# Moving the bf16 high-part casts of the K and Q splits from ScalarE to GpSimd, with a longer max lead, an earlier V prologue and one fewer flush per step

A Trainium2 kernel in raw Bass, reviewed for correctness before it was run.

## The reference

~~~python
import numpy as np
import jax
import jax.numpy as jnp
def _softmax(x, axis=-1):
    return jax.nn.softmax(x, axis=axis)
def _gelu(x):
    return jax.nn.gelu(x, approximate=True)
def _silu(x):
    return jax.nn.silu(x)
def _sigmoid(x):
    return jax.nn.sigmoid(x)
def _layernorm(x, axis=-1, eps=1e-05):
    m = jnp.mean(x, axis=axis, keepdims=True)
    v = jnp.var(x, axis=axis, keepdims=True)
    return (x - m) / jnp.sqrt(v + eps)
def _scatter_add(tgt, idx, src, axis=0):
    return tgt.at[idx].add(src)
def _segment_sum(src, seg, n):
    return jax.ops.segment_sum(src, seg, n)
kernel_name = 'mk_xattn_seq_d2_seqx_r8_492f7a'
def setup_inputs(seed: int=0):
    np.random.seed(seed)
    _w = jnp.asarray
    def _rec_inputs():
        import jax
        import jax.numpy as jnp
        _rk = jax.random.key(seed)
        x = -0.0003929 + 0.9999 * jax.random.normal(jax.random.fold_in(_rk, 1), (4, 256, 512), jnp.float32)
        _lenS = 256 - jax.random.randint(jax.random.fold_in(_rk, 7), (4,), 0, max(1, 256 // 4) + 1, jnp.int32)
        _lenS2 = 1601 - jax.random.randint(jax.random.fold_in(_rk, 8), (4,), 0, max(1, 1601 // 4) + 1, jnp.int32)
        _ctx_4096P = jax.random.normal(jax.random.fold_in(_rk, 11), (4, 16, 512), jnp.float32)
        _ctx_4096c = jax.random.dirichlet(jax.random.fold_in(_rk, 511), 0.3 * jnp.ones((16,), jnp.float32), (4, 1601))
        _ctx_4096t = jnp.einsum('bsk,bkd->bsd', _ctx_4096c, _ctx_4096P)
        _ctx_4096t = _ctx_4096t * jax.lax.rsqrt(jnp.mean(jnp.square(_ctx_4096t)) + 1e-12) * 0.953939
        ctx_4096 = 2.81802e-05 + 1.00001 * (_ctx_4096t + 0.3 * jax.random.normal(jax.random.fold_in(_rk, 611), (4, 1601, 512), jnp.float32))
        _validS = jnp.arange(256)[None, :] < _lenS[:, None]
        _validS2 = jnp.arange(1601)[None, :] < _lenS2[:, None]
        _causal = jnp.tril(jnp.ones((256, 256), dtype=bool))
        mask_BxS2_ik0 = jnp.where(jnp.broadcast_to(_validS2[:, :], (4, 1601)), 0, 1).astype(jnp.int32)
        return (x, ctx_4096, mask_BxS2_ik0)
    x, ctx_4096, mask_BxS2_ik0 = _rec_inputs()
    def _L0_xattn_setup():
        import jax, jax.numpy as jnp
        import numpy as np
        H = 512
        NH = 32
        NKV = 8
        HD = H // NH
        R = 16
        SCALING = 32.0 / 16.0
        def _lora_linear(x, W, A, B):
            return x @ W + SCALING * (x @ A @ B)
        key = jax.random.key(seed)
        ks = jax.random.split(key, 16)
        d = {'hidden_states': jax.random.normal(ks[0], (4, 128, H), jnp.float32), 'traces': jax.random.normal(ks[1], (4, 128, H), jnp.float32), 'Wq': jax.random.normal(ks[2], (H, H), jnp.float32) * 0.02, 'Aq': jax.random.normal(ks[3], (H, R), jnp.float32) * 0.02, 'Bq': jax.random.normal(ks[4], (R, H), jnp.float32) * 0.02, 'Wk': jax.random.normal(ks[5], (H, NKV * HD), jnp.float32) * 0.02, 'Ak': jax.random.normal(ks[6], (H, R), jnp.float32) * 0.02, 'Bk': jax.random.normal(ks[7], (R, NKV * HD), jnp.float32) * 0.02, 'Wv': jax.random.normal(ks[8], (H, NKV * HD), jnp.float32) * 0.02, 'Av': jax.random.normal(ks[9], (H, R), jnp.float32) * 0.02, 'Bv': jax.random.normal(ks[10], (R, NKV * HD), jnp.float32) * 0.02, 'Wo': jax.random.normal(ks[11], (H, H), jnp.float32) * 0.02, 'Ao': jax.random.normal(ks[12], (H, R), jnp.float32) * 0.02, 'Bo': jax.random.normal(ks[13], (R, H), jnp.float32) * 0.02}
        return d
    _L0_xattn_all = _L0_xattn_setup()
    _L0_xattn_in = {k: v for k, v in _L0_xattn_all.items() if k in ('Wq', 'Aq', 'Bq', 'Wk', 'Ak', 'Bk', 'Wv', 'Av', 'Bv', 'Wo', 'Ao', 'Bo')}
    del _L0_xattn_all
    def _L1_xattn_setup():
        import jax, jax.numpy as jnp
        import numpy as np
        H = 512
        NH = 32
        HD = H // NH
        key = jax.random.key(seed)
        ks = jax.random.split(key, 12)
        B, L, V = (2, 128, 128)
        s = 1.0 / np.sqrt(H)
        return {'hidden_states': jax.random.normal(ks[0], (B, L, H), jnp.float32), 'vision_features': jax.random.normal(ks[1], (B, V, H), jnp.float32), 'attention_mask': jax.random.randint(ks[2], (B, V), 0, 2, jnp.int32), 'Wq': jax.random.normal(ks[3], (H, H), jnp.float32) * s, 'bq': jnp.zeros((H,), jnp.float32), 'Wk': jax.random.normal(ks[4], (H, H), jnp.float32) * s, 'bk': jnp.zeros((H,), jnp.float32), 'Wv': jax.random.normal(ks[5], (H, H), jnp.float32) * s, 'bv': jnp.zeros((H,), jnp.float32), 'Wo': jax.random.normal(ks[6], (H, H), jnp.float32) * s, 'bo': jnp.zeros((H,), jnp.float32), 'ln_g': jnp.ones((H,), jnp.float32), 'ln_b': jnp.zeros((H,), jnp.float32)}
    _L1_xattn_all = _L1_xattn_setup()
    _L1_xattn_in = {k: v for k, v in _L1_xattn_all.items() if k in ('Wq', 'bq', 'Wk', 'bk', 'Wv', 'bv', 'Wo', 'bo', 'ln_g', 'ln_b')}
    del _L1_xattn_all
    return {'x': x, 'ctx_4096': ctx_4096, 'mask_BxS2_ik0': mask_BxS2_ik0, 'L0_xattn_Wq': _L0_xattn_in['Wq'], 'L0_xattn_Aq': _L0_xattn_in['Aq'], 'L0_xattn_Bq': _L0_xattn_in['Bq'], 'L0_xattn_Wk': _L0_xattn_in['Wk'], 'L0_xattn_Ak': _L0_xattn_in['Ak'], 'L0_xattn_Bk': _L0_xattn_in['Bk'], 'L0_xattn_Wv': _L0_xattn_in['Wv'], 'L0_xattn_Av': _L0_xattn_in['Av'], 'L0_xattn_Bv': _L0_xattn_in['Bv'], 'L0_xattn_Wo': _L0_xattn_in['Wo'], 'L0_xattn_Ao': _L0_xattn_in['Ao'], 'L0_xattn_Bo': _L0_xattn_in['Bo'], 'L1_xattn_Wq': _L1_xattn_in['Wq'], 'L1_xattn_bq': _L1_xattn_in['bq'], 'L1_xattn_Wk': _L1_xattn_in['Wk'], 'L1_xattn_bk': _L1_xattn_in['bk'], 'L1_xattn_Wv': _L1_xattn_in['Wv'], 'L1_xattn_bv': _L1_xattn_in['bv'], 'L1_xattn_Wo': _L1_xattn_in['Wo'], 'L1_xattn_bo': _L1_xattn_in['bo'], 'L1_xattn_ln_g': _L1_xattn_in['ln_g'], 'L1_xattn_ln_b': _L1_xattn_in['ln_b']}
def reference(x, ctx_4096, mask_BxS2_ik0, L0_xattn_Wq, L0_xattn_Aq, L0_xattn_Bq, L0_xattn_Wk, L0_xattn_Ak, L0_xattn_Bk, L0_xattn_Wv, L0_xattn_Av, L0_xattn_Bv, L0_xattn_Wo, L0_xattn_Ao, L0_xattn_Bo, L1_xattn_Wq, L1_xattn_bq, L1_xattn_Wk, L1_xattn_bk, L1_xattn_Wv, L1_xattn_bv, L1_xattn_Wo, L1_xattn_bo, L1_xattn_ln_g, L1_xattn_ln_b):
    import jax
    import jax.numpy as jnp
    def _L0_xattn_ref(hidden_states, traces, Wq, Aq, Bq, Wk, Ak, Bk, Wv, Av, Bv, Wo, Ao, Bo):
        import jax, jax.numpy as jnp
        import numpy as np
        H = 512
        NH = 32
        NKV = 8
        HD = H // NH
        R = 16
        SCALING = 32.0 / 16.0
        def _lora_linear(x, W, A, B):
            return x @ W + SCALING * (x @ A @ B)
        bsz, q_len, _ = hidden_states.shape
        t_len = traces.shape[1]
        groups = NH // NKV
        q = _lora_linear(hidden_states, Wq, Aq, Bq).reshape(bsz, q_len, NH, HD)
        q = jnp.transpose(q, (0, 2, 1, 3))
        k = _lora_linear(traces, Wk, Ak, Bk).reshape(bsz, t_len, NKV, HD)
        v = _lora_linear(traces, Wv, Av, Bv).reshape(bsz, t_len, NKV, HD)
        k = jnp.transpose(k, (0, 2, 1, 3))
        v = jnp.transpose(v, (0, 2, 1, 3))
        k = jnp.repeat(k, groups, axis=1)
        v = jnp.repeat(v, groups, axis=1)
        scores = jnp.einsum('bhqd,bhtd->bhqt', q, k) / jnp.sqrt(jnp.asarray(HD, q.dtype))
        attn = jax.nn.softmax(scores, axis=-1)
        context = jnp.einsum('bhqt,bhtd->bhqd', attn, v)
        context = jnp.transpose(context, (0, 2, 1, 3)).reshape(bsz, q_len, H)
        out = _lora_linear(context, Wo, Ao, Bo)
        return hidden_states + out
    def _L1_xattn_ref(hidden_states, vision_features, attention_mask, Wq, bq, Wk, bk, Wv, bv, Wo, bo, ln_g, ln_b):
        import jax, jax.numpy as jnp
        import numpy as np
        H = 512
        NH = 32
        HD = H // NH
        B, L, _ = hidden_states.shape
        Vn = vision_features.shape[1]
        Q = (hidden_states @ Wq.T + bq).reshape(B, L, NH, HD)
        K = (vision_features @ Wk.T + bk).reshape(B, Vn, NH, HD)
        Vv = (vision_features @ Wv.T + bv).reshape(B, Vn, NH, HD)
        scores = jnp.einsum('blhd,bvhd->bhlv', Q, K) / np.sqrt(HD).astype(np.float32)
        mask = (attention_mask != 0)[:, None, None, :]
        scores = jnp.where(mask, scores, -jnp.inf)
        attn = jax.nn.softmax(scores, axis=-1)
        ctx = jnp.einsum('bhlv,bvhd->blhd', attn, Vv).reshape(B, L, H)
        attn_out = ctx @ Wo.T + bo
        x = hidden_states + attn_out
        mu = jnp.mean(x, axis=-1, keepdims=True)
        var = jnp.mean(jnp.square(x - mu), axis=-1, keepdims=True)
        return (x - mu) / jnp.sqrt(var + 1e-05) * ln_g + ln_b
    x = _L0_xattn_ref(x, ctx_4096, L0_xattn_Wq, L0_xattn_Aq, L0_xattn_Bq, L0_xattn_Wk, L0_xattn_Ak, L0_xattn_Bk, L0_xattn_Wv, L0_xattn_Av, L0_xattn_Bv, L0_xattn_Wo, L0_xattn_Ao, L0_xattn_Bo)
    x = _L1_xattn_ref(x, ctx_4096, mask_BxS2_ik0, L1_xattn_Wq, L1_xattn_bq, L1_xattn_Wk, L1_xattn_bk, L1_xattn_Wv, L1_xattn_bv, L1_xattn_Wo, L1_xattn_bo, L1_xattn_ln_g, L1_xattn_ln_b)
    return x
_drawn_inputs = setup_inputs
def setup_inputs(seed=0):
    import zlib
    import numpy as np
    out = dict(_drawn_inputs(seed))
    spreads = {'L1_xattn_bq': (0.0, 0.422),
     'L1_xattn_bk': (0.0, 0.8),
     'L1_xattn_bv': (0.0, 0.1),
     'L1_xattn_bo': (0.0, 0.1),
     'L1_xattn_ln_g': (1.0, 0.2),
     'L1_xattn_ln_b': (0.0, 0.1)}
    factors = {'L0_xattn_Wq': 8.0,
     'L0_xattn_Aq': 8.0,
     'L0_xattn_Bq': 8.0,
     'L0_xattn_Wk': 8.0,
     'L0_xattn_Ak': 8.0,
     'L0_xattn_Bk': 8.0,
     'L0_xattn_Av': 3.667,
     'L0_xattn_Bv': 3.395,
     'L0_xattn_Ao': 3.808,
     'L0_xattn_Bo': 3.964}
    for name, (base, spread) in spreads.items():
        noise = np.random.default_rng([zlib.crc32(name.encode()), seed]).standard_normal(out[name].shape)
        drawn = base * np.exp(spread * noise) if base else spread * noise
        out[name] = jnp.asarray(drawn.astype(out[name].dtype))
    for name, factor in factors.items():
        out[name] = (out[name] * factor).astype(out[name].dtype)
    return out
~~~

## The kernel before

This version passed the check below.

Parts that the change does not touch are left out, as marked.

~~~python
import concourse.bass as bass
import concourse.mybir as mybir
from concourse.alu_op_type import AluOpType as ALU
from contextlib import ExitStack
F32, BF16, I32 = mybir.dt.float32, mybir.dt.bfloat16, mybir.dt.int32
ACT = mybir.ActivationFunctionType
AX = mybir.AxisListType
class Signal:
    def __init__(self, sem):
        self.sem, self.value = sem, 0
    def next(self, by=1):
        self.value += by
        return self.value
class Queue:
    def __init__(self):
        self.steps, self.reached = [], {}
    def wait(self, mark):
        if mark is None:
            return
        signal, value = mark
        if value > self.reached.get(signal, 0):
            self.reached[signal] = value
            self.steps.append(lambda e: e.wait_ge(signal.sem, value))
    def do(self, make, signal=None, by=1):
        if signal is None:
            self.steps.append(make)
            return None
        self.steps.append(lambda e: make(e).then_inc(signal.sem, by))
        return signal, signal.next(by)
    def play(self, engine):
        for step in self.steps:
            step(engine)
def cross_attention_pair(nc, x, xT, ctxT, mask, w0, w1, out):
    B, S, H = x.shape
    T = ctxT.shape[2]
    P = 128
    HD = 16
    NH = H // HD
    NKV = w0["Wk"].shape[1] // HD
    RANK = w0["AqT"].shape[0]
    LORA = 32.0 / RANK
    KT = H // P
    QT = S // P
    GH = 4
    UB = NH // GH
    L0 = B * UB
    UNITS = 2 * L0
    TT = 124
    NT = -(-T // TT)
    CT = 4
    CW = CT * TT
    NC = -(-T // CW)
    MW = -(-T // 4)
    NM = -(-T // MW)
    QROWS = QT * 8
    ROWS = QT * GH
    CHUNKS = ROWS * NM
    KPARTS = (0, 1, 2, 0, 1, 0)
    MROW = 6 * HD
    KMAX, KEXP = MROW + 1, MROW + 3
    VW = HD + 1
    VCOLS = 8 * VW + 15
    NEG = -1.0e30
    SCALE = HD ** -0.5
    EPS = 1e-5
    LEAD = 10
    LAG = 3
    PLACES = 2 * (LAG + 1)
    def tile(i):
        return i * TT, min(TT, T - i * TT)
    ctx = ExitStack()
    with ctx:
        def sb(name, shape, dt=F32):
            return ctx.enter_context(nc.sbuf_tensor(name, shape, dt))
        def sig(name):
            return Signal(ctx.enter_context(nc.semaphore(name)))
        ctx_sb = sb("ctx_sb", [P, KT, T])
        k_flat = sb("k_flat", [KEXP, 12 * T], BF16)
        k_stack = k_flat[:, :].rearrange("p (h t) -> p h t", t=T)
        k_parts = sb("k_parts", [P, 2, 3, CW], BF16)
        full = sb("full", [P, 2, CW])
        rest = sb("rest", [P, CW])
        v_sb = sb("v_sb", [P, 2, NT, VCOLS])
        p_sb = sb("p_sb", [P, PLACES, 512])
        wq = sb("wq", [P, KT, H])
        wo = sb("wo", [P, KT, H])
        wk0 = sb("wk0", [P, KT, NKV * HD])
        wv0 = sb("wv0", [P, KT, NKV * HD])
        wk1 = sb("wk1", [P, KT, H])
        wv1 = sb("wv1", [P, KT, H])
        x_sb = sb("x_sb", [P, B * QT, H])
        xt_sb = sb("xt_sb", [P, 2, KT, S])
        q_nat = sb("q_nat", [P, 2, QT * 8, MROW], BF16)
        q_stack = sb("q_stack", [KEXP, 3, GH, S], BF16)
        m_nat = sb("m_nat", [P, 2, ROWS, 32], BF16)
        o_sb = sb("o_sb", [P, 2, S])
        att = sb("att", [P, QT, H])
        att_t = sb("att_t", [P, KT, S])
        row_bias = sb("row_bias", [P, 5, H])
        col_bias = sb("col_bias", [P, KT])
        k_dram = nc.dram_tensor("k_dram", [2, 3, P, T], BF16, kind="Internal").ap()
        ident = sb("ident", [P, P])
        ident16 = sb("ident16", [P, P], BF16)
        valid_rows = sb("valid_rows", [NT, B, TT])
        valid = sb("valid", [TT, B, NT])
        neg_row = sb("neg_row", [B, T], BF16)
        chunk_max = sb("chunk_max", [P, 2, ROWS, NM])
        neg_max = sb("neg_max", [P, 2, ROWS])
        recip = sb("recip", [P, 2, QT, GH])
        stats = sb("stats", [P, QT, 6])
        moments = sb("moments", [P, QT, 2])
        rstd = sb("rstd", [P, QT])
        lora_a = att_t[0:RANK, :, :].rearrange("p k s -> p (k s)")
        lora_b = att[0:RANK, :, :].rearrange("p q h -> p (q h)")
# ... lines 115 to 117 left out
        score_bank = [ctx.enter_context(nc.psum_tensor(f"score{i}", [P, 512], F32)) for i in range(2)]
        max_bank = [ctx.enter_context(nc.psum_tensor(f"max{i}", [P, 512], F32)) for i in range(3)]
        value_bank = ctx.enter_context(nc.psum_tensor("value", [P, 512], F32))
        work_bank = [ctx.enter_context(nc.psum_tensor(f"work{i}", [P, 512], F32)) for i in range(2)]
# ... lines 122 to 128 left out
        s_work = sig("s_work")
        s_act = sig("s_act")
        s_dve = sig("s_dve")
        s_split = sig("s_split")
        s_ones = sig("s_ones")
        s_w = {n: sig(f"s_w_{n}") for n in ("lora_a0", "lora_b0", "lora_a1", "lora_b1", "wq", "wk0", "wv0", "wo", "wk1", "wv1",
# ... lines 135 to 139 left out
        s_out = sig("s_out")
        pe, act, dve, pool, sp = Queue(), Queue(), Queue(), Queue(), Queue()
        def load(dst, src, signal):
            return sp.do(lambda e: e.dma_start(dst, src), signal, 16)
        work_free = [None, None]
        work_turn = [0]
        later = []
        filling = [False]
        def work():
# ... lines 149 to 151 left out
            for entry in [x for x in later if x[0] == n]:
                later.remove(entry)
                entry[1]()
            pe.wait(work_free[n])
            return n, work_bank[n]
        def work16():
            n, _ = work()
            return n, work_bank16[n]
        def flush():
            while later:
                later.pop(0)[1]()
        def const(make):
            mark = pool.do(make, s_const)
            pool.wait(mark)
            return mark
        const(lambda e: e.memset(ident[:, :], 0.0))
# ... lines 168 to 178 left out
        def constant_rows(g, queue, signal):
            rows = k_stack[:, 4 * g:4 * (g + 1), :]
            queue.wait((signal, signal.value))
            ones = queue.do(lambda e: e.memset(rows[MROW:KEXP, :, :], 1.0), signal)
            queue.wait(ones)
# ... lines 184 to 202 left out
        w_loaded, w_ready = {}, {}
        def load_w(name, dst, src):
            w_loaded[name] = load(dst[:, :, :], by_tile(src), s_w[name])
        lora_read = [None, None]
        lora_slot = {"k": 0, "q": 1, "v": 0, "o": 1}
# ... lines 208 to 213 left out
        def fold_lora(n):
            dst, _, name = weights[n]
            s = lora_slot[n]
            for mark in (*a_loaded[n], w_loaded[name]):
                pe.wait(mark)
                dve.wait(mark)
            for k in range(KT):
# ... lines 221 to 225 left out
                dve.wait(full_mark)
                work_free[i] = dve.do(lambda e, k=k, bank=bank: e.scalar_tensor_tensor(
                    out=dst[:, k, :], in0=bank[:, 0:widths[n]], scalar=LORA, in1=dst[:, k, :],
                    op0=ALU.mult, op1=ALU.add), s_dve)
                w_ready[name] = work_free[i]
            lora_read[s] = full_mark
        load_lora("k")
        load_w("wk0", wk0, w0["Wk"])
        load_ctx(0, 0)
        load_lora("q")
        load_w("wq", wq, w0["Wq"])
        load_xt(0)
        for c in range(1, NC):
            load_ctx(0, c)
        load_w("wv0", wv0, w0["Wv"])
        tiles_zero = dve.do(lambda e: e.memset(mask_tiles, 0), s_dve)
        sp.wait(tiles_zero)
        for b in range(B):
            load(mask_rows[b:b + 1, :], mask[b:b + 1, :], s_w["mask"])
            load(mask_tiles[0:NT - 1, b, :], mask[b, 0:(NT - 1) * TT].rearrange("(i t) -> i t", t=TT),
                 s_w["mask"])
            mask_loaded = load(mask_tiles[NT - 1:NT, b, 0:T - (NT - 1) * TT], mask[b:b + 1, (NT - 1) * TT:T],
                               s_w["mask"])
        masks = {}
        def read_mask():
            dve.wait(mask_loaded)
            masks["neg"] = dve.do(lambda e: e.tensor_scalar(neg_row[:, :], mask_rows, 0.0, NEG, ALU.is_equal,
                                                            ALU.mult), s_dve)
            masks["rows"] = dve.do(lambda e: e.tensor_scalar(valid_rows[:, :, :], mask_tiles, 0.0, None,
                                                             ALU.not_equal), s_dve)
            for n in range(PLACES):
                p_free[n] = masks["rows"]
        p_free = [None] * PLACES
        def turn_mask():
            i, bank = work()
            pe.wait(masks["rows"])
            pe.wait(ident_done)
            for b in range(B):
                mark = pe.do(lambda e, b=b: e.transpose(bank[0:TT, b * NT:(b + 1) * NT], valid_rows[:, b, :],
                                                        ident[0:NT, 0:NT]), s_work)
            dve.wait(mark)
            work_free[i] = dve.do(lambda e: e.tensor_copy(
                valid[:, :, :], bank[0:TT, 0:B * NT].rearrange("p (b i) -> p b i", b=B)), s_dve)
            return work_free[i]
        full_free = [None, None]
        split_turn = [0]
        def split(mark, bank, i, n, dst, bias, dst_free):
            s = split_turn[0] % 2
            split_turn[0] += 1
            act.wait(mark)
            act.wait(full_free[s])
            act.wait(dst_free)
            work_free[i] = act.do(lambda e: e.activation(full[:, s, 0:n], bank[:, 0:n], ACT.Identity,
                                                         bias=bias), s_act)
            act.wait(work_free[i])
            high = act.do(lambda e: e.activation(dst[:, 0, :], full[:, s, 0:n], ACT.Copy), s_act)
            pool.wait(high)
            pool.wait(dst_free)
            pool.wait((s_split, s_split.value))
            pool.do(lambda e: e.tensor_tensor(rest[:, 0:n], full[:, s, 0:n], dst[:, 0, :], ALU.subtract),
                    s_split)
            mid = pool.do(lambda e: e.tensor_tensor(dst[:, 1, :], full[:, s, 0:n], dst[:, 0, :],
                                                    ALU.subtract), s_split)
            pool.wait(mid)
            full_free[s] = pool.do(lambda e: e.tensor_tensor(dst[:, 2, :], rest[:, 0:n], dst[:, 1, :],
                                                             ALU.subtract), s_split)
            return full_free[s]
        part_turn = [0]
        k_parts_read = [None, None]
        k_dram_ready = [None, None]
        k_dram_read = [[], []]
        v_ready = [None, None]
        v_read = [None, None]
        q_nat_ready = [None, None]
        q_nat_read = [None, None]
        def product(box, lhs, rhs, m, n, k, first_waits=(), off=0):
            if k == 0:
                box["i"], box["bank"] = work()
            filling[0] = k < KT - 1
            for mark in first_waits:
                pe.wait(mark)
            bank = box["bank"]
            make = lambda e: e.matmul(bank[0:m, off:off + n], lhs, rhs, start=(k == 0), stop=(k == KT - 1))
            return pe.do(make, s_work if k == KT - 1 else None)
        def k_tasks(layer, col, group):
            w = wk1 if layer else wk0
            tasks = []
            for c in range(NC):
                lo, hi = c * CW, min(T, (c + 1) * CW)
                box = {}
                for k in range(KT):
                    def task(c=c, k=k, lo=lo, hi=hi, box=box):
                        mark = product(box, w[:, k, col * P:(col + 1) * P], ctx_sb[:, k, lo:hi], P, hi - lo, k,
                                       (ctx_loaded[c], w_loaded["wk1"] if layer else w_ready["wk0"]))
                        if k == KT - 1:
                            ctx_read[c] = mark
                            bias = col_bias[:, col:col + 1] if layer else 0.0
                            def reader():
                                if layer:
                                    act.wait(w_loaded["cols"])
                                s = part_turn[0] % 2
                                part_turn[0] += 1
                                parts = split(mark, box["bank"], box["i"], hi - lo, k_parts[:, s, :, 0:hi - lo],
                                              bias, k_parts_read[s])
                                sp.wait(parts)
                                for m in k_dram_read[group % 2]:
                                    sp.wait(m)
                                k_parts_read[s] = load(
                                    k_dram[group % 2, :, :, lo:hi].rearrange("a p t -> p a t"),
                                    k_parts[:, s, :, 0:hi - lo], s_kdw[s])
                                k_dram_ready[group % 2] = list(k_parts_read)
                            later.append((box["i"], reader))
                    tasks.append(task)
            return tasks
        def q_tasks(layer, b, pair):
            tasks = []
            box, slot, col = {}, pair % 2, pair % (UB // 2)
            for q in range(QT):
                for k in range(KT):
                    def task(q=q, k=k):
                        if q:
                            filling[0] = k < KT - 1
                            pe.wait(xt_ready[b % 2])
                        lhs, rhs = xt_sb[:, b % 2, k, q * P:(q + 1) * P], wq[:, k, col * P:(col + 1) * P]
                        if q == 0:
                            product(box, lhs, rhs, P, P, k,
                                    (xt_ready[b % 2], w_loaded["wq1"] if layer else w_ready["wq"]))
                            filling[0] = True
                            return
                        bank = box["bank"]
                        mark = pe.do(lambda e: e.matmul(bank[:, q * P:(q + 1) * P], lhs, rhs, start=(k == 0),
                                                        stop=(k == KT - 1)), s_work if k == KT - 1 else None)
                        if k == KT - 1:
                            xt_read[b % 2] = mark
                            later.append((box["i"], lambda: split_q(layer, mark, box, slot, col)))
                    tasks.append(task)
            return tasks
        def split_q(layer, mark, box, slot, col):
            s, bank = split_turn[0] % 2, box["bank"]
            split_turn[0] += 1
            dve.wait(mark)
            dve.wait(full_free[s])
            if layer:
                dve.wait(w_loaded["rows"])
                bias = row_bias[:, 4, col * P:(col + 1) * P].rearrange("p (o n) -> p o n", o=1)\
                    .broadcast_to([P, QT, P])
                make = lambda e: e.tensor_tensor(full[:, s, 0:S].rearrange("p (q n) -> p q n", q=QT),
                                                 bank[:, 0:S].rearrange("p (q n) -> p q n", q=QT), bias, ALU.add)
            else:
                make = lambda e: e.tensor_copy(full[:, s, 0:S], bank[:, 0:S])
            work_free[box["i"]] = dve.do(make, s_dve)
            one = full[:, s, 0:S].rearrange("p (n d) -> p n d", d=HD)
            left = rest[:, 0:S].rearrange("p (n d) -> p n d", d=HD)
            dst = q_nat[:, slot, :, :].rearrange("p n (r d) -> p n r d", d=HD)
            def times(v, r):
                return v.rearrange("p n (o d) -> p n o d", o=1).broadcast_to([P, QROWS, r, HD])
            act.wait(work_free[box["i"]])
            act.wait(q_nat_read[slot])
            high = act.do(lambda e: e.activation(dst[:, :, 0:3, :], times(one, 3), ACT.Copy), s_act)
            pool.wait(high)
            pool.wait((s_split, s_split.value))
            pool.do(lambda e: e.tensor_tensor(left, one, dst[:, :, 0, :], ALU.subtract), s_split)
            mid = pool.do(lambda e: e.tensor_tensor(dst[:, :, 3:5, :], times(one, 2), dst[:, :, 0:2, :],
                                                    ALU.subtract), s_split)
            pool.wait(mid)
            full_free[s] = q_nat_ready[slot] = pool.do(lambda e: e.tensor_tensor(
                dst[:, :, 5, :], left, dst[:, :, 3, :], ALU.subtract), s_split)
        def v_tasks(layer, b, col, slot, after=None):
            w = wv1 if layer else wv0
            tasks = []
            if layer:
                def ones_task():
                    pool.wait(v_read[slot])
                    pool.wait(valid_t)
                    pool.wait(v_const)
                    ones = pool.do(lambda e: e.tensor_copy(
                        v_sb[0:TT, slot, :, HD:8 * VW:VW],
                        valid[:, b, :].rearrange("p (i o) -> p i o", o=1).broadcast_to([TT, NT, 8])), s_ones)
                    v_ones[slot] = ones
                tasks.append(ones_task)
            for i in range(NT):
                t0, tn = tile(i)
                c = i // CT
                box = {}
                for k in range(KT):
                    def task(i=i, k=k, t0=t0, tn=tn, c=c, box=box):
                        mark = product(box, ctx_sb[:, k, t0:t0 + tn], w[:, k, col * P:(col + 1) * P], tn, P, k,
                                       (ctx_loaded[c], w_loaded["wv1"] if layer else w_ready["wv0"]))
                        if k == KT - 1:
                            ctx_read[c] = mark
                            def reader():
                                act.wait(mark)
                                act.wait(v_read[slot])
                                act.wait(v_const)
                                dst = v_sb[0:tn, slot, i, 0:8 * VW].rearrange("p (h e) -> p h e", e=VW)
                                src = box["bank"][0:tn, 0:P].rearrange("p (h d) -> p h d", d=HD)
                                if layer:
                                    act.wait(valid_t)
                                    make = lambda e: e.activation(dst[:, :, 0:HD], src, ACT.Copy,
                                                                  scale=valid[0:tn, b, i:i + 1])
                                else:
                                    make = lambda e: e.activation(dst[:, :, 0:HD], src, ACT.Copy)
                                work_free[box["i"]] = v_ready[slot] = act.do(make, s_act)
                            later.append((box["i"], reader))
                            if after is not None and (i % CT == CT - 1 or i == NT - 1):
                                load_ctx(after, c)
                    tasks.append(task)
            return tasks
        v_ones = [v_const, v_const]
        x_ready = [None] * (B * QT)
        def turn_x_tasks(b):
            tasks = []
            for q in range(QT):
                def task(q=q):
# ... lines 440 to 445 left out
                    def reader():
                        act.wait(mark)
                        act.wait(xt_read[b % 2])
                        work_free[i] = xt_ready[b % 2] = act.do(lambda e: e.activation(
                            xt_sb[:, b % 2, :, q * P:(q + 1) * P],
                            bank[:, :].rearrange("p (k s) -> p k s", k=KT), ACT.Copy), s_act)
                    later.append((i, reader))
                tasks.append(task)
# ... lines 454 to 488 left out
        def turn_q(u):
            i, bank16 = work16()
            s, slot = u % 3, u // 2 % 2
            pe.wait(q_nat_ready[slot])
            pe.wait(ident16_done)
            for h in range(GH):
                for q in range(QT):
                    last = h == GH - 1 and q == QT - 1
                    mark = pe.do(lambda e, h=h, q=q: e.transpose(
                        bank16[0:MROW, (h * QT + q) * P:(h * QT + q + 1) * P],
                        q_nat[:, slot, q * 8 + GH * (u % 2) + h, :], ident16[:, :]), s_work if last else None)
            q_nat_read[slot] = mark
            def reader():
                dve.wait(mark)
                for m in q_slot_read[s] or ():
                    dve.wait(m)
                work_free[i] = q_slot_ready[s] = dve.do(lambda e: e.tensor_copy(
                    q_stack[0:MROW, s, :, :].rearrange("d h q -> d (h q)"), bank16[0:MROW, :]), s_dve)
                q_unit[s] = u
# ... lines 508 to 512 left out
        def max_chunk():
# ... lines 514 to 534 left out
            if at == CHUNKS - 1:
# ... lines 536 to 541 left out
                dve.wait(m_const)
                high = dve.do(lambda e: e.tensor_copy(m_nat[:, u % 2, :, 1], neg_max[:, u % 2, :]), s_dve)
                dve.wait(high)
                low = dve.do(lambda e: e.tensor_tensor(m_nat[:, u % 2, :, 2], neg_max[:, u % 2, :],
                                                       m_nat[:, u % 2, :, 1], ALU.subtract), s_dve)
# ... lines 547 to 552 left out
        def max_rows(u, low):
# ... lines 554 to 561 left out
            def reader():
# ... lines 563 to 565 left out
                dve.wait(max_done[s])
                work_free[i] = m_slot_ready[s] = dve.do(lambda e: e.tensor_copy(
                    q_stack[MROW:KEXP, s, :, :].rearrange("d h q -> d (h q)"), bank16[MROW:KEXP, :]), s_dve)
                m_unit[s] = u
# ... lines 570 to 574 left out
        def scores(u, i, half):
# ... lines 576 to 597 left out
            if i == NT - 1 and half == 1:
                q_slot_read[s] = (mark,)
                if u >= L0 or u % 4 == 3:
                    k_slot_read[g] = (mark, )
            act.wait(mark)
            act.wait(p_free[place])
            score_free[n % 2] = act.do(lambda e: e.activation(
                p_sb[0:tn, place, :], bank[0:tn, :], ACT.Exp, scale=SCALE), s_exp)
            exp_done[u, i, half] = score_free[n % 2], place
        def values(u, i):
            t0, tn = tile(i)
            slot = (u // UB) % 2 if u < L0 else ((u - L0) // 2) % 2
            if i == 0:
                pe.wait(value_free[0])
                pe.wait(v_ready[slot])
                pe.wait(v_ones[slot])
            places = []
            for half in range(2):
# ... lines 616 to 618 left out
            for j in range(GH):
                head = u % UB if u < L0 else 4 * (u % 2) + j
                done = pe.do(lambda e, j=j, head=head: e.matmul(
                    value_bank[32 * j:32 * j + 32, 0:S], v_sb[0:tn, slot, i, head * VW:head * VW + 32],
                    p_sb[0:tn, places[j // 2], j % 2 * S:(j % 2 + 1) * S], start=(i == 0),
                    stop=(i == NT - 1)), s_value if j == GH - 1 else None)
            for place in places:
                p_free[place] = done
            if i == NT - 1:
                v_read[slot] = done
                finish(u, done)
        o_read = [None, None]
# ... lines 631 to 634 left out
        def finish(u, done):
# ... lines 636 to 641 left out
            def turn():
# ... lines 643 to 649 left out
                def reader():
# ... lines 651 to 654 left out
                    for q in range(QT):
                        m = dve.do(lambda e, q=q: e.tensor_tensor(
# ... lines 657 to 659 left out
                            ALU.mult), s_dve)
                    work_free[i] = att_ready[0] = m
                    att_unit[0] = u
                later.append((i, reader))
# ... lines 664 to 666 left out
        def out_tasks(layer, b):
# ... lines 668 to 678 left out
            for q in range(QT):
                def task(q=q):
# ... lines 681 to 687 left out
                    def reader():
                        act.wait(mark)
                        act.wait(att_t_read[0])
                        work_free[i] = att_t_ready[q] = act.do(lambda e: e.activation(
                            att_t[:, :, q * P:(q + 1) * P], bank[:, :].rearrange("p (k s) -> p k s", k=KT),
                            ACT.Copy), s_act)
                    later.append((i, reader))
                tasks.append(task)
# ... lines 696 to 710 left out
        def add(b, q, mark, box):
            row, bank = b * QT + q, box["bank"]
            dve.wait(mark)
            dve.wait(x_loaded)
            work_free[box["i"]] = x_ready[row] = dve.do(lambda e: e.tensor_tensor(
                x_sb[:, row, :], bank[:, :], x_sb[:, row, :], ALU.add), s_dve)
        slow = []
# ... lines 718 to 720 left out
        def norm(b, q, mark, box):
# ... lines 722 to 724 left out
            dve.wait(x_ready[row])
            work_free[box["i"]] = added = dve.do(lambda e: e.tensor_tensor(y, bank[:, :], y, ALU.add), s_dve)
            def biased():
                dve.wait(added)
# ... lines 729 to 740 left out
            def root():
                act.wait(norm_ready[0])
                norm_ready[0] = act.do(lambda e: e.activation(rstd[:, :], rstd[:, :], ACT.Sqrt), s_act)
            def inverse():
                dve.wait(norm_ready[0])
                norm_ready[0] = dve.do(lambda e: e.reciprocal(rstd[:, :], rstd[:, :]), s_dve)
            slow.extend((variance, root, inverse))
            for r in range(QT):
                slow.append(lambda r=r: normalise(b, r))
        norm_ready = [None] * QT
        def normalise(b, q):
            y = x_sb[:, b * QT + q, :]
            dve.wait(norm_ready[0])
            done = dve.do(lambda e: e.tensor_scalar(y, y, moments[:, q, 0:1], rstd[:, q:q + 1], ALU.subtract,
                                                    ALU.mult), s_dve)
            pool.wait(done)
            pool.wait((s_split, s_split.value))
            done = pool.do(lambda e: e.tensor_tensor(y, y, row_bias[:, 2, :], ALU.mult), s_split)
            pool.wait(done)
            done = pool.do(lambda e: e.tensor_tensor(y, y, row_bias[:, 3, :], ALU.add), s_split)
            sp.wait(done)
            load(out[b, q * P:(q + 1) * P, :], y, s_out)
        def run(tasks):
            for t in tasks:
                t()
            flush()
        fold_lora("k")
        load_lora("v")
        first_k = k_tasks(0, 0, 0)
        run(first_k[:KT])
        fold_lora("q")
        load_w("wo", wo, w0["Wo"])
        load_lora("o")
        run(q_tasks(0, 0, 0))
        constant_rows(0, dve, s_dve)
        run(first_k[KT:])
        stack(0)
        run(q_tasks(0, 0, 1))
        turn_q(0)
        turn_q(1)
        flush()
        for g in (1, 2):
            constant_rows(g, pool, s_split)
        fold_lora("v")
        read_mask()
        valid_t = turn_mask()
        load_w("wk1", wk1, w1["Wk"])
        load_w("wv1", wv1, w1["Wv"])
        x_loaded = load(x_sb[:, :, :], x.rearrange("b (q p) h -> p (b q) h", p=P), s_w["x"])
        for n, v in enumerate(("bv", "bo", "ln_g", "ln_b", "bq")):
            w_loaded["rows"] = load(row_bias[:, n, :], w1[v].rearrange("(o n) -> o n", o=1)
                                    .broadcast_to([P, H]), s_w["rows"])
        w_loaded["cols"] = load(col_bias[:, :], w1["bk"], s_w["cols"])
        v0 = v_tasks(0, 0, 0, 0)
        AHEAD = 3 * KT
        assert len(v0) <= AHEAD + CHUNKS + LEAD
        run(v0[:AHEAD])
        for n in range(CHUNKS + LEAD):
            max_chunk()
            if AHEAD + n < len(v0):
                v0[AHEAD + n]()
            turn_all(1)
        flush()
        fold_lora("o")
        flush()
        def after_value(u):
            tasks = []
            if u % UB == 0 and u > 0:
                b = u // UB - 1
                tasks += out_tasks(b // B, b % B)
            v = u + 2
            if v % 2 == 0 and L0 <= v < UNITS:
                b = (v - L0) // UB
                last = v % UB == UB - 2 and b + 1 < B
                own = v_tasks(1, b, v % UB // 2, v // 2 % 2, b + 1 if last else None)
                tasks = tasks[:1] + own[:1 + 2 * KT] + tasks[1:] + own[1 + 2 * KT:]
            return tasks
        def window(u):
            tasks = []
            if u == L0 + 1:
                def task():
                    sp.wait(wo_read[0])
                    load_w("wo1", wo, w1["Wo"])
                tasks.append(task)
            if u < L0 - UB:
                b = u // UB + 1
                at = u % UB
                vt, kt = v_tasks(0, b, 0, b % 2), k_tasks(0, 0, b)
                if at == 0:
                    for c in range(NC):
                        tasks.append(lambda c=c: load_ctx(b, c))
                    tasks.append(lambda: load_xt(b))
                if at < 3:
                    n = KT * -(-len(vt) // (3 * KT))
                    tasks += v_rest.setdefault(b, vt)[at * n:(at + 1) * n]
                elif at < 6:
                    n = KT * -(-len(kt) // (3 * KT))
                    tasks += k_rest.setdefault(b, kt)[(at - 3) * n:(at - 2) * n]
            if u == L0 - 6:
                for c in range(NC):
                    tasks.append(lambda c=c: load_ctx(0, c))
            v = u + 3
            if v % 2 == 0 and 4 <= v < UNITS:
                layer, b = v // L0, v % L0 // UB
                if layer:
                    tasks += k_tasks(1, v % UB // 2, v // 2)
                tasks += q_tasks(layer, b, v // 2)
                if v == L0 - 2:
                    def task():
                        sp.wait(xt_read[(B - 1) % 2])
                        load_w("wq1", wq, w1["Wq"])
                    tasks.append(task)
            if u + 4 >= L0 and (u + 4) % UB == 0 and u + 4 < UNITS:
                tasks += turn_x_tasks((u + 4 - L0) // UB)
            return tasks
        v_rest, k_rest = {}, {}
        waiting = []
        for u in range(UNITS):
            if u + 2 < UNITS:
                stack(u + 2)
            tasks = window(u)
            ran = 0
            base = max_turn[0]
            for i in range(NT):
                if i in (LAG, LAG + 2):
                    while filling[0]:
                        tasks[ran]()
                        ran += 1
                    if i == LAG and u + 2 < UNITS:
                        turn_q(u + 2)
                    if i == LAG + 2:
                        assert not u or att_unit[0] == u - 1
                        tasks[ran:ran] = after_value(u)
                goal = base + CHUNKS * (i + 1) // NT
                scores(u, i, 0)
                flush()
                if max_turn[0] < goal:
                    max_chunk()
                scores(u, i, 1)
                upto = max(ran, ran + (len(tasks) - ran) // (NT - i))
                mid = (ran + upto + 1) // 2
                while ran < mid:
                    tasks[ran]()
                    ran += 1
                    turn_all(step_now[0])
                if max_turn[0] < goal and max_turn[0] < UNITS * CHUNKS:
                    max_chunk()
                waiting.append((u, i))
                if len(waiting) > LAG:
                    values(*waiting.pop(0))
                while ran < upto:
                    tasks[ran]()
                    ran += 1
                    turn_all(step_now[0])
                while max_turn[0] < goal and max_turn[0] < UNITS * CHUNKS:
                    max_chunk()
                while turns and turns[0][0] < step_now[0]:
                    if filling[0]:
                        tasks[ran]()
                        ran += 1
                    turn_all(step_now[0])
                step_now[0] += 1
                flush()
                step_norm()
        while waiting:
            values(*waiting.pop(0))
        turn_all(step_now[0] + 1)
        flush()
        run(out_tasks(1, B - 1))
        while slow:
            step_norm()
        for s in s_kdw:
            sp.wait((s, s.value))
        sp.wait((s_out, s_out.value))
        block = ctx.enter_context(nc.Block())
        block.sync(lambda e: sp.play(e))
        block.tensor(lambda e: pe.play(e))
        block.scalar(lambda e: act.play(e))
        block.vector(lambda e: dve.play(e))
        block.gpsimd(lambda e: pool.play(e))
def kernel(**inputs):
    import numpy as np
    import concourse.bacc as bacc
    from concourse.bass_utils import run_bass_kernel_spmd
    a = {k: np.asarray(v) for k, v in inputs.items()}
    H = a["x"].shape[2]
# ... lines 927 to 942 left out
    t = {k: nc.dram_tensor(k, v.shape, mybir.dt.from_np(v.dtype), kind="ExternalInput").ap()
         for k, v in arrays.items()}
    out = nc.dram_tensor("out", a["x"].shape, F32, kind="ExternalOutput").ap()
# ... lines 946 to 950 left out
~~~

## The change

The change takes work off ScalarE, which also runs every softmax exponential. In `split` and `split_q` the first bf16 part is now cast by GpSimd from the SBUF copy in `full`, so all three parts come from one engine and one semaphore. The row-max pass runs 12 chunks ahead instead of 10, and one more V tile is computed before the prologue's interleaved loop. Pending bank readers are now drained once per inner step, or when their bank is taken again, rather than twice.

~~~diff
--- before.py
+++ after.py
@@ -62,9 +62,9 @@
     VCOLS = 8 * VW + 15
     NEG = -1.0e30
     SCALE = HD ** -0.5
     EPS = 1e-5
-    LEAD = 10
+    LEAD = 12
     LAG = 3
     PLACES = 2 * (LAG + 1)
     def tile(i):
         return i * TT, min(TT, T - i * TT)
@@ -273,16 +273,15 @@
             s = split_turn[0] % 2
             split_turn[0] += 1
             act.wait(mark)
             act.wait(full_free[s])
-            act.wait(dst_free)
             work_free[i] = act.do(lambda e: e.activation(full[:, s, 0:n], bank[:, 0:n], ACT.Identity,
                                                          bias=bias), s_act)
-            act.wait(work_free[i])
-            high = act.do(lambda e: e.activation(dst[:, 0, :], full[:, s, 0:n], ACT.Copy), s_act)
-            pool.wait(high)
+            pool.wait(work_free[i])
             pool.wait(dst_free)
             pool.wait((s_split, s_split.value))
+            high = pool.do(lambda e: e.tensor_copy(dst[:, 0, :], full[:, s, 0:n]), s_split)
+            pool.wait(high)
             pool.do(lambda e: e.tensor_tensor(rest[:, 0:n], full[:, s, 0:n], dst[:, 0, :], ALU.subtract),
                     s_split)
             mid = pool.do(lambda e: e.tensor_tensor(dst[:, 1, :], full[:, s, 0:n], dst[:, 0, :],
                                                     ALU.subtract), s_split)
@@ -378,13 +377,13 @@
             left = rest[:, 0:S].rearrange("p (n d) -> p n d", d=HD)
             dst = q_nat[:, slot, :, :].rearrange("p n (r d) -> p n r d", d=HD)
             def times(v, r):
                 return v.rearrange("p n (o d) -> p n o d", o=1).broadcast_to([P, QROWS, r, HD])
-            act.wait(work_free[box["i"]])
-            act.wait(q_nat_read[slot])
-            high = act.do(lambda e: e.activation(dst[:, :, 0:3, :], times(one, 3), ACT.Copy), s_act)
+            pool.wait(work_free[box["i"]])
+            pool.wait(q_nat_read[slot])
+            pool.wait((s_split, s_split.value))
+            high = pool.do(lambda e: e.tensor_copy(dst[:, :, 0:3, :], times(one, 3)), s_split)
             pool.wait(high)
-            pool.wait((s_split, s_split.value))
             pool.do(lambda e: e.tensor_tensor(left, one, dst[:, :, 0, :], ALU.subtract), s_split)
             mid = pool.do(lambda e: e.tensor_tensor(dst[:, :, 3:5, :], times(one, 2), dst[:, :, 0:2, :],
                                                     ALU.subtract), s_split)
             pool.wait(mid)
@@ -791,9 +790,9 @@
             w_loaded["rows"] = load(row_bias[:, n, :], w1[v].rearrange("(o n) -> o n", o=1)
                                     .broadcast_to([P, H]), s_w["rows"])
         w_loaded["cols"] = load(col_bias[:, :], w1["bk"], s_w["cols"])
         v0 = v_tasks(0, 0, 0, 0)
-        AHEAD = 3 * KT
+        AHEAD = 4 * KT
         assert len(v0) <= AHEAD + CHUNKS + LEAD
         run(v0[:AHEAD])
         for n in range(CHUNKS + LEAD):
             max_chunk()
@@ -872,9 +871,8 @@
                         assert not u or att_unit[0] == u - 1
                         tasks[ran:ran] = after_value(u)
                 goal = base + CHUNKS * (i + 1) // NT
                 scores(u, i, 0)
-                flush()
                 if max_turn[0] < goal:
                     max_chunk()
                 scores(u, i, 1)
                 upto = max(ran, ran + (len(tasks) - ran) // (NT - i))
~~~

## The check

The check is the build for the chip, then a run in the instruction-level simulator with its race detector on. The run must end, and the outputs must be finite and agree with the reference within bounds. The ways it can end:

A. it passes
B. a data race: two accesses to the same memory (SBUF, PSUM or DRAM) that nothing orders, a PSUM bank conflict among them
C. a semaphore race: a wait that different increments can meet, or an increment or clear that is not ordered with a wait and can change what the wait sees
D. deadlock or hang: instructions wait on each other for ever, whether the build finds the cycle, the simulator stops, or the run times out
E. NaN or inf turns up in an output or on the way
F. wrong values: finite, but they differ from the reference by more than the check allows
G. a read of memory that was never written or still holds another tile's data, or an access out of bounds
H. the build refuses the kernel: no space, an operand or instruction that the hardware rules do not allow, or a check of the builder such as low-precision accumulation
I. the chip stops the program with an error

## The review, before the run

**`split` (K parts).** ScalarE writes `full[:, s, 0:n]` after `act.wait(full_free[s])`. GpSimd reads it after `pool.wait(work_free[i])`, which is that activation's mark on `s_act`. ScalarE no longer touches `dst`, so dropping `act.wait(dst_free)` is sound. The new writer of `dst[:, 0, :]` keeps `pool.wait(dst_free)`, so the DMA reading `k_parts` has finished first.

The cast is followed by `pool.wait(high)`, so both subtractions see the new part. The third subtraction waits on `mid`. A count of `mid` on `s_split` also covers the earlier `rest` write, because only GpSimd increments `s_split`. `rest` is reused only after `pool.wait((s_split, s_split.value))`. The store waits on `parts`, the last of the four counts, so it covers the cast. Safe.

**`split_q`.** VectorE fills `full` after `dve.wait(full_free[s])`, and GpSimd waits for that mark. The reuse of `q_nat` is guarded by `pool.wait(q_nat_read[slot])`, now on the engine that writes. Pair p is produced in unit 2p-3. The slot's last reader, `turn_q(2p-3)`, was issued in unit 2p-5, so the mark is already set. PE waits on `q_nat_ready[slot]`, the last GpSimd count, which includes the copy.

**Operands.** `times(one, 3)` is [128, 16, 3, 16], the same shape as `dst[:, :, 0:3, :]`. GpSimd already ran the same broadcast form with 2 copies. `full` is in SBUF, so the Trainium skill's PSUM page, which bars GpSimd from PSUM, is respected. The cast's rounding can differ without harm, since the residual is taken from the stored part.

**Lost ScalarE waits.** The remaining ScalarE ops shown each wait for their own inputs and buffers: `p_free[place]`, `xt_read`, `v_read[slot]`, `att_t_read[0]`, `norm_ready[0]`. None needs the removed waits.

**Counts and deadlock.** There are 80 K splits and 32 Q splits. At four increments each, they add 448 to `s_split`. Every mark is created when its step is queued, and waits name only marks that exist. The in-order queues therefore follow generation order, and no cycle can form.

**`LEAD = 12`.** CHUNKS is 8*4 = 32 and NT is 13. In unit u, 20 chunks finish unit u+1, and unit u+2's first chunk comes at i = 8, where the goal is 22. `stack(u + 2)` is issued before the loop and `turn_q(u + 2)` at i = 3, with its reader drained by the end of that step. Both precede the first use. `max_rows` for u+1 is also scheduled at i = 8, well before `scores(u + 1, 0, 0)`. Three `q_stack` slots still hold u, u+1 and u+2. The unguarded `max_chunk()` after the first half was already reached past the last unit before the change.

**`AHEAD = 4 * KT`.** `v0` has 13*4 = 52 tasks, and the assert asks 52 <= 16+32+12 = 60. At n = 31, when unit 0's maxima finish, task 47 has just closed a product, so `filling` is false, as task 43 left it before.

**Removed `flush()`.** This deserves the least trust, because readers set marks that later tasks look up. The end-of-step flush remains, so only work added between it and `scores(u, i, 0)` can be affected. That is the product closed by `while filling[0]` at i = 3 or 5, and `turn_q` at i = 3.

`work()` runs the pending reader of a bank before handing the bank out, and the banks appear to alternate, so readers keep their order. `q_unit` and `q_slot_ready` are needed only from i = 8. `att_unit` is asserted at the top of i = 5, after the flush ending i = 4. A K, Q or V reader left pending sets nothing that the next task in that step looks up in the visible code. A hidden task that evaluates a readiness mark before `work()` would be one possible way in, but tasks inside a step already ran without this flush.

Chances: A 92%, B 2.5%, C 0.5%, D 1%, E 0.5%, F 1.5%, G 1%, H 1%, I 0%.

Forecast: A

## The result

The version passed the check.

## Which parts matter

Each of these was run through the same check:

- the change without its part at lines 66 to 66 (from `LEAD = 10`) of the kernel before: passed the check
- the change without its part at lines 277 to 285 (from `act.wait(dst_free)`) of the kernel before: passed the check
- the change without its part at lines 382 to 386 (from `act.wait(work_free[box["i"]])`) of the kernel before: passed the check

## Why

The K split holds because each shared tile now passes from ScalarE to GpSimd once, with a wait at each end. ScalarE writes `full[:, s, 0:n]` after `act.wait(full_free[s])`, and GpSimd begins after `pool.wait(work_free[i])`. ScalarE no longer touches `dst`, so the removed `act.wait(dst_free)` guards no ScalarE access that remains. The kept `pool.wait(dst_free)` holds the cast until the earlier store has read `k_parts`.

Inside GpSimd, `pool.wait(high)` stands between the cast and both subtractions that read `dst[:, 0, :]`. `pool.wait(mid)` stands before the third. In the code shown only GpSimd increments `s_split`, so reaching the count of `mid` also means the cast and the write of `rest` are done. The mark stored in `full_free[s]` is therefore later than every read of that `full` slot. Dropping `pool.wait(work_free[i])` would leave the read of `full` unordered with ScalarE's write, which is a data race. Dropping `pool.wait(high)` would leave only GpSimd's program order between the cast and its readers (neither was run).

The Q split follows the same pattern. VectorE fills `full`, and GpSimd waits for that mark and for `pool.wait(q_nat_read[slot])`. That second wait moved together with the write. Left on ScalarE, it would not itself have held back GpSimd. Here the order would still follow from the other wait: VectorE fills `full` after the projection's `s_work` mark, which TensorE posts after the mark of the transposes that read the slot (not run).

Numerically each residual is taken from the stored bf16 part. A difference in rounding between engines would move into the next part.

The counts agree with the marks, because `Queue.do` advances the expected value and attaches the increment together. The 80 K splits and 32 Q splits now post 448 increments instead of 336, and each wait takes its value from the same counter.

`LEAD = 12` moves the max pass earlier but stays inside its inputs. The prologue runs 44 chunks, so 20 chunks of unit u finish unit u+1. The goal is 19 at i = 7 and 22 at i = 8, so unit u+2's first chunk comes at i = 8, against i = 9 with a lead of 10. `turn_q(u + 2)` is issued at i = 3. A lead so large that this chunk came before i = 3 would need an unturned Q (not run).

`AHEAD = 4 * KT` keeps whole products: at n = 31 the loop runs `v0[47]`, the last of its four matmuls, so `filling[0]` is false. The assert reads 52 <= 60.

Without the mid-step `flush()`, `work()` still runs a bank's pending reader before returning that bank, and the flush at the end of each step remains. `assert not u or att_unit[0] == u - 1` is evaluated at i = 5 of every unit while the program is generated, and it held.

The three runs with a part left out also passed, so the lead and both casts each fit with the rest in either form. None of the runs puts the mid-step flush back or restores `AHEAD`, so those two are shown only as part of passing wholes. The bodies of `max_chunk` and `max_rows` are partly left out, `stack` and the bank choice in `work()` wholly, and for these the passing check stands in for a reading.

## On a chip

The pass says nothing about whether the move is faster. The Trainium skill's SBUF page describes a port pair shared by VectorE and GpSimd as an exclusive lock, so the new GpSimd casts can block, or be blocked by, VectorE copies in a two-port mode. Nothing shown measures that, or any run on a chip.

## The review in hindsight

The forecast was right. The deciding step was pairing each removed ScalarE wait with the engine that now writes: "ScalarE no longer touches `dst`, so dropping `act.wait(dst_free)` is sound. The new writer of `dst[:, 0, :]` keeps `pool.wait(dst_free)`". The same check on `q_nat_read[slot]` closed the Q half.

The lead was settled with numbers, first use at i = 8 against `turn_q` at i = 3, and not by trusting the constant.

The review put its least trust in the removed `flush()` and said where hidden code could defeat the argument. The result agrees, but no run isolates that part. Its case for reader order also rests on banks that "appear to alternate", which the left-out lines of `work()` would have to confirm.

## What to carry to other kernels

When a step moves to another engine, list the waits its old engine made for it and check that the new engine makes each one before its first read or write. A wait left on the old engine does not by itself hold back the new one. When a run-ahead distance grows, work out the new first use of each input in loop steps and compare it with the step that issues the producer. When a drain point is removed, find the remaining point that drains each buffer before it is reused.
